# A change to a kernel

A Trainium2 kernel in Tile for eight cores. Each change is traced through the code before it is run; then its result is given, and at the end why.

## The inputs

From the reference program:

~~~python
kernel_name = 'mk_xattn_seq_d2_seqx_r4_44d6f7'
~~~

The reference program's inputs, by name, type and shape, before any split over the cores:

~~~text
x: bfloat16 [2, 512, 320]
ctx_768: bfloat16 [2, 1024, 192]
L0_xattn_Wq: bfloat16 [320, 320]
L0_xattn_Wk: bfloat16 [192, 320]
L0_xattn_Wv: bfloat16 [192, 320]
L0_xattn_Wq_ca: bfloat16 [4, 320]
L0_xattn_Wk_ca: bfloat16 [192, 320]
L0_xattn_Wv_ca: bfloat16 [192, 320]
L0_xattn_Wout: bfloat16 [320, 320]
L0_xattn_b_out: bfloat16 [320]
L1_xattn_n1_g: bfloat16 [320]
L1_xattn_n1_b: bfloat16 [320]
L1_xattn_q1: bfloat16 [320, 320]
L1_xattn_k1: bfloat16 [320, 320]
L1_xattn_v1: bfloat16 [320, 320]
L1_xattn_o1_w: bfloat16 [320, 320]
L1_xattn_o1_b: bfloat16 [320]
L1_xattn_n2_g: bfloat16 [320]
L1_xattn_n2_b: bfloat16 [320]
L1_xattn_q2: bfloat16 [320, 320]
L1_xattn_k2: bfloat16 [192, 320]
L1_xattn_v2: bfloat16 [192, 320]
L1_xattn_o2_w: bfloat16 [320, 320]
L1_xattn_o2_b: bfloat16 [320]
L1_xattn_n3_g: bfloat16 [320]
L1_xattn_n3_b: bfloat16 [320]
L1_xattn_ff_w1: bfloat16 [320, 2560]
L1_xattn_ff_b1: bfloat16 [2560]
L1_xattn_ff_w2: bfloat16 [1280, 320]
L1_xattn_ff_b2: bfloat16 [320]
~~~

## The kernel

This version passes the check below. Parts that the changes do not touch are left out, as marked.

~~~python
import numpy as np
import ml_dtypes
from concourse import bass, mybir
from concourse.kernels.custom_comms.operand import DstId, remote_transfer
from concourse.libnrt import (
    PhysicalAddress,
    get_dma_mask_from_physical,
    logical_to_physical_core_id,
)
BF = mybir.dt.bfloat16
F32 = mybir.dt.float32
ACT = mybir.ActivationFunctionType
ALU = mybir.AluOpType
POOL = mybir.EngineType.Pool
EPS = 1e-5
CW = 51
def input_shard_spec():
    return {}
def _phys(node4):
    return [logical_to_physical_core_id(lg, node4, trn_type="TRN2") for lg in range(128)]
def _bf(a):
    return np.ascontiguousarray(np.asarray(a, np.float32).astype(ml_dtypes.bfloat16))
def _ap(base, *dims):
    return bass.AP(base.tensor, base.offset, [base.ap[0], *[list(d) for d in dims]])
def kernel(tc, ins, outs):
    nc = tc.nc
    out = outs[0]
    V, A, PE, G, SP = nc.vector, nc.scalar, nc.tensor, nc.gpsimd, nc.sync
    I = {k: v for k, v in ins.items()}
# ... lines 30 to 58 left out
    with tc.sbuf_pool(name="yp", bufs=1) as yp, ExitStack() as st:
        wp = st.enter_context(tc.sbuf_pool(name="wp", bufs=1))
        kp = st.enter_context(tc.sbuf_pool(name="kp", bufs=2))
# ... lines 62 to 64 left out
        psM = st.enter_context(tc.psum_pool(name="psM", bufs=2))
        def wt(name, shape, dt=BF):
            return wp.tile(shape, dt, name=name)
# ... lines 68 to 89 left out
        def slc(name, src, p, k):
            t = wt(name, [p, k, 80])
            A.dma_start(out=t[:], in_=src[:, bass.ds(aquad * 80, 80)].rearrange("(c p) n -> p c n", p=p))
            return t
# ... lines 94 to 103 left out
        def ld192(eng, name, src, pad=0):
            t = wt(name, [96, 2, 320 + pad])
            eng.dma_start(out=t[:, :, 0:320], in_=src[:].rearrange("(c p) n -> p c n", p=96))
            return t
        def ld320(eng, name, src, n=320, pad=0):
            t = wt(name, [128, 3, n + pad])
            eng.dma_start(out=t[:, 0:2, 0:n], in_=src[0:256, :].rearrange("(c p) n -> p c n", p=128))
            eng.dma_start(out=t[0:64, 2, 0:n], in_=src[256:320, :])
            G.memset(t[64:128, 2, :], 0.0)
            return t
        def ldrow(eng, name, src, n=320):
            t = wt(name, [64, n])
            eng.dma_start(out=t[:], in_=src[:].unsqueeze(0).to_broadcast([64, n]))
            return t
# ... lines 118 to 143 left out
        o1 = ld320(SP, "o1", W1("o1_w"))
        o1b = ldrow(SP, "o1b", W1("o1_b"))
        q2 = ld320(SP, "q2", W1("q2"), pad=64)
        o2 = ld320(SP, "o2", W1("o2_w"))
        o2b = ldrow(SP, "o2b", W1("o2_b"))
        w1 = wt("w1", [128, 3, 2560])
        w2 = wt("w2", [128, 10, 320])
        def load_ff(after):
            V.tensor_copy(out=w1[0:1, 0:2, 0:1], in_=after)
            V.tensor_copy(out=w2[0:1, 0:2, 0:1], in_=after)
            SP.dma_start(out=w1[:, 0:2, :], in_=W1("ff_w1")[0:256, :].rearrange("(c p) n -> p c n", p=128))
            G.memset(w1[64:128, 2, :], 0.0)
            SP.dma_start(out=w1[0:64, 2, :], in_=W1("ff_w1")[256:320, :])
            SP.dma_start(out=w1[64:65, 2, :], in_=W1("ff_b1")[:].unsqueeze(0))
            SP.dma_start(out=w2[:], in_=W1("ff_w2")[:].rearrange("(c p) n -> p c n", p=128))
        fb2 = ldrow(SP, "fb2", W1("ff_b2"))
        def dup_tail(w):
            kn = w.shape[1]
            if kn == 2:
                G.tensor_copy(out=w[:, :, 320:384], in_=w[:, :, 256:320])
            else:
                G.tensor_copy(out=w[:, :, 320:384], in_=w[:, :, 256:320])
        ones = wt("ones", [128, 64])
# ... lines 167 to 180 left out
        ks = [wt("ks%d" % h, [128, 64, 3]) for h in range(2)]
        hT = [[[wt("hT%d_%d_%d" % (s, h, c), [128, 128 if s == 0 else 64]) for c in range(3)] for h in range(2)] for s in range(3)]
        for h in range(2):
            G.memset(vs[h][:, :, 32:33], 1.0)
            for c in range(3):
                G.memset(hT[0][h][c][:, 64:128], 0.0)
        ypay = [wt("ypay%d" % h, [64, 324]) for h in range(2)]
        for h in range(2):
            G.memset(ypay[h][:, 320:324], 0.0)
        kall = [wt("kall%d" % h, [128, 4, 192]) for h in range(2)]
        vall = [wt("vall%d" % h, [128, 2, 330]) for h in range(2)]
        orv = [wt("orv%d" % h, [64, 384]) for h in range(2)]
        Onp = [wt("Onp%d" % h, [64, 384]) for h in range(2)]
        zp = [wt("zp%d" % h, [64, 384]) for h in range(2)]
        for t in (*orv, *Onp, *zp):
            G.memset(t[:, 320:384], 0.0)
        k2r = wt("k2r", [128, 4, 768])
        v2r = wt("v2r", [128, 4, 660])
        ybuf = yp.tile([128, 8, 324], BF, name="ybuf")
# ... lines 200 to 207 left out
        same = _phys(0) == _phys(1)
        narm = 128 if same else 512
        def peers(arm, dests, per):
            ph = _phys(arm.node_id_4 & 1)
# ... lines 212 to 215 left out
            for d in dests:
# ... lines 217 to 221 left out
                taken |= m
                res.append((DstId(rid=arm.pa.rid, pnc=PhysicalAddress.from_phys(pd).pnc), m))
            return res
        passed = cc.remote_sem_update_broadcast(cc.sems[4]).ins
        def flat(t):
            return t.rearrange("p a b -> p (a b)") if len(t.shape) == 3 else t
        def send_group(sem, per, build, acquire):
            for arm in tc.SwitchCoreId([POOL], n=narm):
                r = arm.logical % 8
                tr = []
                lo = r - r % 4
                for d, (dst, m) in enumerate(peers(arm, range(lo, lo + 4), 4)):
                    es = [e for e in range(16) if m >> e & 1]
                    pieces = build(r % 4, d)
                    n = 4 // len(pieces)
                    for i, (src, to) in enumerate(pieces):
                        mk = sum(1 << e for e in es[n * i : n * i + n])
                        tr.append(remote_transfer(dst_ids=[dst], dma_engine_mask=mk, remote_sem=cc.sems[sem].sem,
                                                  src=src, dst=to))
                cc.remote_dma_fused(tr)
            cc.wait_inc(cc.sems[sem], 16, acquire=acquire)
        def send_kv(h):
            def build(r, d):
                hb = 64 * (r % 2)
                return [(flat(ks[h][:]), kall[h][:, r, :]), (flat(vs[h][:]), vall[h][hb : hb + 64, r // 2, :])]
            send_group(h, 2, build, [kall[h][:], vall[h][:]])
        def send_o(h):
            def build(r, d):
                return [(on0[h][64 * (d % 2) : 64 * (d % 2) + 64, d // 2, :], orv[h][:, r * 80 : (r + 1) * 80])]
            send_group(5 + h, 4, build, [orv[h][:]])
        def send_k2():
            def build(r, d):
                return [(flat(k2o[:]), k2r[:, r, :]), (v2o[:].rearrange("p c t d -> p (c t d)"), v2r[:, r, :])]
            send_group(7, 2, build, [k2r[:], v2r[:]])
        def send_y(h):
            for arm in tc.SwitchCoreId([POOL], n=narm):
                r = arm.logical % 8
                [(dst, m)] = peers(arm, [0], 8)
                cc.remote_dma_fused([
                    remote_transfer(dst_ids=[dst], dma_engine_mask=m, remote_sem=cc.sems[2 + h].sem,
                                    src=ypay[h][:], dst=ybuf[64 * h : 64 * h + 64, r, :])
                ])
                if r == 0:
                    cc.wait_inc(cc.sems[2 + h], 64, acquire=[ybuf[:]])
        def M(shape, dt=F32, name="M"):
            return psM.tile(shape, dt, name="M")
        def dup(base, n, step=160, cnt=64):
            return _ap(base, (step, 2), (1, cnt))
        def mm(o, l, r, start, stop, **kw):
            return PE.matmul(o, lhsT=l, rhs=r, start=start, stop=stop, **kw)
        bank = [None]
        def keep(n=1, w=180):
            for _ in range(n):
                mm(bank[0][:, 330 : 330 + w], zer[:, 0:128], zer[:, 0:w], False, False, skip_group_check=True)
        def newO(n=1):
            O = psO.tile([128, 512], F32, name="O")
            for _ in range(n):
                mm(O[:, :], zer[:, 0:128], zer[:], True, False, skip_group_check=True)
            bank[0] = O
            return O
        nl = [0]
        def rcp(src, p):
            n = int(np.prod(src.shape[1:]))
            r = rall[0:p, nl[0] : nl[0] + n]
            nl[0] += n
            if len(src.shape) == 3:
                r = r.rearrange("p (a b) -> p a b", a=src.shape[1])
            V.reciprocal(out=r, in_=src)
            return r
        KC = ((0, 128), (1, 128), (2, 64))
        pe = tc.manual_schedule(engines={mybir.EngineType.PE})
        st.enter_context(pe)
        class Pipe:
            def __init__(self):
                self.q = []
            def add(self, scores, outputs):
                P = scores()
                self.q.append(lambda: outputs(P))
            def pop(self):
                self.q.pop(0)()
            def push(self, scores, outputs):
                self.add(scores, outputs)
                if len(self.q) > 2:
                    self.pop()
            def flush(self):
                while self.q:
                    self.q.pop(0)()
        pipe = Pipe()
        Oca = newO(9)
        xbT = wt("xbT", [128, 4, 512])
        for c in range(4):
            o, i = xa[:, c, :, 0:40], xb[:, c].rearrange("p (h d) -> p h d", h=8)
            V.tensor_copy(out=o, in_=i)
        xps = [psS.tile([128, 2, 512], F32, name="S")[:, 0].bitcast(BF).rearrange("p (t n) -> p t n", t=2) for _ in range(2)]
# ... lines 316 to 319 left out
        V.tensor_copy(out=xbT[:, 0:2, :], in_=xps[0])
# ... lines 321 to 325 left out
        V.tensor_copy(out=qc[:], in_=ps[:])
        for _ in range(4):
            mm(Oca[:, :], zer[:, 0:128], zer[:], True, False, skip_group_check=True)
        V.tensor_copy(out=wqp[0:40, :, :, 0:40], in_=wqs[0:40].rearrange("p c (h d) -> p c h d", h=2))
        V.tensor_copy(out=wqp[64:104, :, :, 0:40], in_=wqs[64:104].rearrange("p c (h d) -> p c h d", h=2))
        V.tensor_copy(out=wkp[:, :, :, 0:40], in_=wks[:].rearrange("p c (h d) -> p c h d", h=2))
        ctxT = wt("ctxT", [96, 2, 1024])
        def ctx_tr(hf, ks=(0, 1)):
            for k in ks:
                ps = M([96, 512], BF)
                for c in range(4):
                    PE.transpose(ps[:, c * 128 : (c + 1) * 128], ctx[:, hf * 4 + c, 96 * k : 96 * k + 96], ident[:])
                if k == 0 or hf:
                    V.tensor_copy(out=ctxT[:, k, hf * 512 : hf * 512 + 512], in_=ps[:])
                else:
                    A.copy(out=ctxT[:, k, hf * 512 : hf * 512 + 512], in_=ps[:])
        q0T = wt("q0T", [128, 512])
        def q0proj():
            ps = M([128, 512])
            for t in range(4):
                mm(ps[:], wqp[:, t].rearrange("p h d -> p (h d)"), xbT[:, t, :], t == 0, t == 3)
            V.tensor_copy(out=q0T[:], in_=ps[:])
        k0T = wt("k0T", [128, 1024])
        def k0proj(hf):
            ps = M([128, 512])
            for k in range(2):
                mm(ps[:], wkp[:, k].rearrange("p h d -> p (h d)"), ctxT[:, k, hf * 512 : hf * 512 + 512], k == 0, k == 1)
            (V.tensor_copy if hf else A.copy)(out=k0T[:, hf * 512 : hf * 512 + 512], in_=ps[:])
        def v0proj(hf):
            ps = M([128, 4, 80])
            for c in range(4):
                for k in range(2):
                    mm(ps[:, c, :], ctxT[:, k, (hf * 4 + c) * 128 : (hf * 4 + c + 1) * 128], wvs[:, k, :], k == 0, k == 1)
            V.tensor_copy(out=v0a[:, 4 * hf : 4 * hf + 4, :, 0:40], in_=ps[:].rearrange("p c (h d) -> p c h d", h=2))
        S40 = 40.0**-0.5
        Ocav = Oca[0:CW, 0:328].rearrange("p (h d) -> p h d", h=8)
        def ca_scores(g):
            S = psS.tile([128, 2, 512], F32, name="S")
            for c in range(2):
                for t in range(4):
                    for i in range(2):
                        o = (c * 4 + t) * CW
                        r = slice(64 * i, 64 * i + 64)
                        mm(S[:, i, o : o + CW], xbT[r, t, (2 * g + c) * 128 : (2 * g + c + 1) * 128], qc[r, t, :], True, True)
            P = pp.tile([128, 2, 8 * CW], BF, name="Pc")
            A.activation(P[:], S[:, :, 0 : 8 * CW], ACT.Exp, scale=S40)
            return P
        def ca_out(g, P):
            for c in range(2):
                for hd in range(8):
                    o = (c * 4 + hd // 2) * CW
                    mm(Ocav[:, hd, :], P[:, hd % 2, o : o + CW], xa[:, 2 * g + c, hd, 0:41],
                       False, g == 1 and c == 1, skip_group_check=True)
        def norm_ca(O, name):
            rc = rcp(O[:, :, 40], CW)
            hs = wt(name, [CW, 384])
            V.memset(hs[:, 320:384], 0.0)
            V.tensor_tensor(out=hs[:, 0:320].rearrange("p (h d) -> p h d", h=8), in0=O[:, :, 0:40],
                            in1=rc.unsqueeze(2).to_broadcast([CW, 8, 40]), op=ALU.mult)
            return hs
        ctx_tr(0)
        Pc0 = ca_scores(0)
# ... lines 388 to 394 left out
        def l0_scores(h, g):
            S = psS.tile([128, 2, 512], F32, name="S")
            for c in range(2):
                for hd in range(2):
                    mm(S[:, hd, c * 256 : (c + 1) * 256], k0T[64 * hd : 64 * hd + 64, (2 * g + c) * 128 : (2 * g + c + 1) * 128],
                       q0v[64 * hd : 64 * hd + 64, :, h, :], True, True)
            P = pp.tile([128, 2, 512], BF, name="P")
            A.activation(P[:], S[:], ACT.Exp, scale=S40)
            return P
        def l0_out(h, g, P):
            if O0[h] is None:
                Oh = newO()
                O0[h] = Oh[:, 0:164].rearrange("p (a b d) -> p a b d", a=2, b=2)
            n = 128 if g < 2 else 127
            for c in range(2):
                for b in range(2):
                    for hd in range(2):
                        mm(O0[h][:, b, hd, :], P[0:n, hd, c * 256 + b * 128 : c * 256 + b * 128 + 128], v0a[0:n, 2 * g + c, hd, :],
                           False, g == 3 and c == 1, skip_group_check=True)
            if g == 3:
                l0_done(h)
        def l0_group(h, g):
            pipe.add(lambda: l0_scores(h, g), lambda P: l0_out(h, g, P))
        def l0_done(h):
            rc = rcp(O0[h][:, :, :, 40], 128)
            V.tensor_tensor(out=on0[h][:].rearrange("p b (h d) -> p b h d", h=2), in0=O0[h][:, :, :, 0:40],
                            in1=rc.unsqueeze(3).to_broadcast([128, 2, 2, 40]), op=ALU.mult)
            send_o(h)
        def tr64(src):
            ps = M([128, 3, 64], BF)
            for c in range(3):
                PE.transpose(ps[:, c, :], src[:, c * 128 : (c + 1) * 128], ident[0:64, 0:64])
            OT = kp.tile([128, 3, 64], BF, name="OT")
            V.tensor_copy(out=OT[:], in_=ps[:])
            return OT
        def o_norm(O, npair, d, h):
            rc = rcp(O[:, :, 2 * d], 128)
            On = Onp[h][:, 0:320].rearrange("p (t i d) -> p t i d", t=npair, i=2)
            for i in range(2):
                sl = slice(64 * i, 64 * i + 64)
                V.tensor_tensor(out=On[:, :, i, :], in0=O[sl, :, i * d : (i + 1) * d],
                                in1=rc[sl].unsqueeze(2).to_broadcast([64, npair, d]), op=ALU.mult)
            return tr64(Onp[h])
        def newX():
            return psO.tile([128, 512], F32, name="O")[0:64, 0:320]
        def o_proj(OT, w, resid, name, h, bnext):
            ps = M([64, 320])
            for c in range(3):
                mm(ps[:], OT[:, c, :], w[:, c, :], c == 0, c == 2)
            x = wt("%s%d" % (name, h), [64, 320], F32)
            V.tensor_tensor(out=x[:], in0=ps[:], in1=resid, op=ALU.add)
            xn = wt("%s%dn" % (name, h), [64, 320], F32)
            return x, xn, bnext
        def resid_next(x, xn, bnext):
            G.tensor_tensor(out=xn[:], in0=x[:], in1=bnext[:], op=ALU.add)
        def stats(x):
            bs = kp.tile([64, 6], F32, name="bs")
            V.bn_stats(out=bs[:], in_=x)
            ag = kp.tile([64, 2], F32, name="ag")
            V.bn_aggr(out=ag[:], in_=bs[:])
            rs = kp.tile([64, 1], F32, name="rs")
            ve = kp.tile([64, 1], F32, name="ve")
            V.tensor_scalar(out=ve[:], in0=ag[:, 1:2], scalar1=EPS, scalar2=None, op0=ALU.add)
            G.tensor_tensor(out=rs[:], in0=ve[:], in1=nhalf[:], op=ALU.pow)
            return ag, rs
        def centred(x, ag, rs, h):
            V.tensor_scalar(out=zp[h][:, 0:320], in0=x, scalar1=ag[:, 0:1], scalar2=rs[:], op0=ALU.subtract, op1=ALU.mult)
        def turned(h):
            ps = M([128, 2, 64], BF)
            pb = M([128, 64], BF)
            tp = (ps[:, 0, :], pb[:], ps[:, 1, :])
            for c in range(3):
                PE.transpose(tp[c], zp[h][:, c * 128 : (c + 1) * 128], ident[0:64, 0:64])
            return tp
        def affine(tp, s, h):
            for c in range(3):
                g, b = lnT[:, c, 2 * s : 2 * s + 1], lnT[:, c, 2 * s + 1 : 2 * s + 2]
                o = hT[s][h][c][:, 0:64]
                if c == 1:
                    A.activation(o, tp[c], ACT.Identity, scale=g, bias=b)
                else:
                    V.tensor_scalar(out=o, in0=tp[c], scalar1=g, scalar2=b, op0=ALU.mult, op1=ALU.add)
            if s:
                keep(3)
            return hT[s][h]
        def scaled(x, ag, rs, s, h):
            centred(x, ag, rs, h)
            return affine(turned(h), s, h)
        def lnorm(x, s, h):
            return scaled(x, *stats(x), s, h)
        def qkT(w, hs, ps=None):
            ps = M([128, 3, 64]) if ps is None else ps
            for u in range(3):
                for c in range(3):
                    mm(ps[:, u, :], w[:, c, 128 * u : 128 * u + 128], hs[c][:, 0:64], c == 0, c == 2)
            return ps
        def qbd(ps, act=False):
            qb = kp.tile([128, 3, 4, 64], BF, name="qb")
            if act:
                for j in range(4):
                    A.activation(qb[:, :, j, :], ps[:], ACT.Identity, scale=mask[:, j : j + 1])
                return qb
            qt = kp.tile([128, 3, 64], BF, name="qt")
            V.tensor_copy(out=qt[:], in_=ps[:])
            for j in range(4):
                V.tensor_scalar(out=qb[:, :, j, :], in0=qt[:], scalar1=mask[:, j : j + 1], scalar2=None, op0=ALU.mult)
            return qb
        def l1_main(O, qb, kfn, vfn, after=None):
            def scores():
                S = psS.tile([128, 2, 512], F32, name="S")
                for u in range(2):
                    for j in range(2):
                        mm(S[:, j, u * 256 : (u + 1) * 256], kfn(64 * j, u),
                           qb()[64 * j : 64 * j + 64, u].rearrange("p s q -> p (s q)"), True, True)
                P = pp.tile([128, 2, 512], BF, name="P")
                A.activation(P[:], S[:], ACT.Exp, scale=0.25)
                return P
            def outputs(P):
                for j in range(2):
                    for u in range(2):
                        for s in range(2):
                            o = u * 256 + s * 128
                            p = 4 * u + 2 * j + s
                            mm(O()[:, p, :], P[:, j, o : o + 128], vfn(p), False, False, skip_group_check=True)
                keep(2)
            pipe.push(scores, outputs)
        def l1_tail(O, qb, kfns, vfns, last):
            n = len(kfns)
            w = 256 * (n // 2)
            def scores():
                S = psS.tile([128, 2, 512], F32, name="S")
                for c in range(n):
                    b = 64 * (c % 2)
                    mm(S[:, c % 2, (c // 2) * 256 : (c // 2) * 256 + 256], kfns[c](b, 2),
                       qb()[b : b + 64, 2].rearrange("p s q -> p (s q)"), True, True)
                P = pp.tile([128, 2, 512], BF, name="P")
                A.activation(P[:, :, 0:w], S[:, :, 0:w], ACT.Exp, scale=0.25)
                return P
            def outputs(P):
                for c in range(n):
                    for s in range(2):
                        o = (c // 2) * 256 + s * 128
                        mm(O()[:, 8 + s, :], P[:, c % 2, o : o + 128], vfns[c](8 + s), False, last and c == n - 1,
                           skip_group_check=True)
                keep(2)
            pipe.push(scores, outputs)
        tok = [_ap(ctxT[:, k, 4 * 128 + 127 : 4 * 128 + 128], (128, 4)) for k in range(2)]
        def tok_bd():
            t = wt("tokbd", [128, 2, 3, 8, 4])
            ps = M([128, 2, 3, 4])
            for i, w in enumerate((wkca, wvca)):
                for c in range(3):
                    for k in range(2):
                        mm(ps[:, i, c, :], w[:, k, 128 * c : 128 * c + 128], tok[k], k == 0, k == 1)
            for c in range(3):
                mk = mask[:, 6 + 8 * c : 14 + 8 * c].unsqueeze(1).unsqueeze(3).to_broadcast([128, 2, 8, 4])
                V.tensor_tensor(out=t[:, :, c], in0=ps[:, :, c].unsqueeze(2).to_broadcast([128, 2, 8, 4]), in1=mk, op=ALU.mult)
            return t
        X1, QB1 = [None, None], [None, None]
        def chainA(h):
            OT = tr64(orv[h])
            yield
            x1 = newX()
            mm(x1, P2T[:, 64 * h : 64 * h + 64], caU[:, h, :], True, False)
            for c in range(3):
                mm(x1, OT[:, c, :], wout[:, c, :], False, c == 2)
            yield
            ar = stats(x1)
            yield
            centred(x1, *ar, h)
            yield
            tp = turned(h)
            yield
            hs = affine(tp, 0, h)
            yield
            pk = qkT(k1, hs)
            V.tensor_copy(out=ks[h][:].rearrange("p q u -> p u q"), in_=pk[:])
            ps = psS.tile([128, 2, 512], F32, name="S")[:, 0, 0:320]
            for c in range(3):
                mm(ps, hs[c][:], v1[:, c, :], c == 0, c == 2)
            A.copy(out=vs[h][:, :, 0:32], in_=ps[0:64].rearrange("p (t d) -> p t d", t=10))
            send_kv(h)
            yield
            ps = psS.tile([128, 2, 512], F32, name="S")[:, 0, 0:192].rearrange("p (u q) -> p u q", u=3) if h == 0 else None
            QB1[h] = qbd(qkT(q1, hs, ps), h == 0)
            yield
            X1[h] = wt("x1n%d" % h, [64, 320], F32)
            V.tensor_tensor(out=X1[h][:], in0=x1, in1=o1b[:], op=ALU.add)
            yield
        def step(g, n=1):
            for _ in range(n):
                next(g, None)
        def k2v2():
            dup_tail(k2)
            ctoT = wt("ctoT", [96, 2, 256])
            ps = psS.tile([128, 2, 512], F32, name="S")[0:96, 0].bitcast(BF)[:, 0:512].rearrange("p (k n) -> p k n", k=2)
            for k in range(2):
                for c in range(2):
                    PE.transpose(ps[:, k, c * 128 : c * 128 + 128], ctxo[:, c, 96 * k : 96 * k + 96], ident[:])
            A.copy(out=ctoT[:], in_=ps)
            yield
            S = psS.tile([128, 2, 512], F32, name="S")
            for u in range(3):
                for k in range(2):
                    mm(S[:, u // 2, (u % 2) * 256 : (u % 2) * 256 + 256], k2[:, k, 128 * u : 128 * u + 128], ctoT[:, k, :],
                       k == 0, k == 1)
            A.copy(out=k2o[:].rearrange("p u n -> p (u n)"), in_=S[:].rearrange("p a b -> p (a b)")[:, 0:768])
            yield
            S = psS.tile([128, 2, 512], F32, name="S")
            for c in range(2):
                for k in range(2):
                    mm(S[:, c, 0:320], ctoT[:, k, c * 128 : (c + 1) * 128], v2[:, k, :], k == 0, k == 1)
            A.copy(out=v2o[:, :, :, 0:32], in_=S[:, :, 0:320].rearrange("p c (t d) -> p c t d", t=10))
            yield
        cA = [chainA(0), chainA(1)]
        kv = k2v2()
        O1 = [None, None]
        dve = st.enter_context(ExitStack())
        dve.enter_context(tc.manual_schedule(engines={mybir.EngineType.DVE}))
        P2T = wt("P2T", [128, 128])
        G.memset(P2T[:], 0.0)
        G.memset(P2T[32:33, :], 1.0)
        G.tensor_copy(out=P2T[64:128, :].rearrange("p (h q) -> p h q", h=2),
                      in_=ident[64:128, 64:128].unsqueeze(1).to_broadcast([64, 2, 64]))
        lnT = wt("lnT", [128, 3, 6], F32)
        V.memset(lnT[64:128, 2, :], 0.0)
        V.memset(lnT[64:65, 2, 5:6], 1.0)
        dup_tail(k1)
        dup_tail(q1)
        l0_group(0, 0)
        ctx_tr(1)
        l0_group(0, 1)
        ca_out(0, Pc0)
        k0proj(1)
        l0_group(1, 0)
        ca_out(1, Pc1)
        cahs = norm_ca(Ocav, "cahs1")
        pipe.pop()
        l0_group(0, 2)
        v0proj(1)
        bd = tok_bd()
        pipe.pop()
        l0_group(0, 3)
        caT = wt("caT", [128, 3, CW])
        ps = M([128, 3, 64], BF)
        for c in range(3):
            PE.transpose(ps[:, c, 0:CW], cahs[:, c * 128 : c * 128 + 128], ident[0:CW, 0:CW])
        V.tensor_copy(out=caT[:], in_=ps[:, :, 0:CW])
# ... lines 643 to 649 left out
        V.tensor_copy(out=q2T[:], in_=ps[:])
# ... lines 651 to 658 left out
        P2s = wt("P2s", [CW, 8], F32)
        V.tensor_reduce(out=P2s[:], in_=P2[:], axis=mybir.AxisListType.X, op=ALU.add)
        rc = rcp(P2s[:], CW)
        P2n = wt("P2n", [CW, 32])
        V.tensor_tensor(out=P2n[:].rearrange("p (h t) -> p h t", h=8), in0=P2[:],
                        in1=rc.unsqueeze(2).to_broadcast([CW, 8, 4]), op=ALU.mult)
        ps = M([128, 3, 6], BF)
        for c, n in KC:
            PE.transpose(ps[0:n, c, :], lnv[:, c * 128 : c * 128 + n], ident[0:6, 0:6])
        V.tensor_copy(out=lnT[:, 0:2, :], in_=ps[:, 0:2, :])
        V.tensor_copy(out=lnT[0:64, 2, :], in_=ps[0:64, 2, :])
        l0_group(1, 3)
        ps = M([32, 320])
        for c in range(3):
            mm(ps[:], bd[:, 1, c].rearrange("p h t -> p (h t)"), wout[:, c, :], c == 0, c == 2)
        V.tensor_copy(out=caU[0:32, 0, :], in_=ps[:])
        A.copy(out=caU[0:32, 1, :], in_=ps[:])
        pipe.pop()
        pipe.pop()
        ps = M([32, 128])
        mm(ps[:], P2n[:], gt[:], True, True)
        V.tensor_copy(out=P2T[0:32, :], in_=ps[:])
        pipe.pop()
        step(kv)
        step(cA[0], 3)
        step(kv)
        step(cA[1], 2)
        step(cA[0])
        step(kv)
        step(cA[0])
        step(cA[1])
        step(cA[0])
        step(cA[1])
        step(cA[0])
        step(cA[1], 2)
        step(cA[0])
        step(cA[1])
        step(cA[0])
        dve.close()
        def newO1(h):
            O1[h] = newO()[:, 0:330].rearrange("p (t d) -> p t d", t=10)
        def kself(kh, c):
            def f(base, u):
                return _ap(kall[kh][base : base + 64, 2 * c, u : u + 1], (3, 128))
            return f
        def vself(kh, c):
            return lambda p: vall[kh][:, c, p * 33 : (p + 1) * 33]
        def selftail(qh, kh, last):
            l1_tail(lambda: O1[qh], lambda: QB1[qh], [kself(kh, c) for c in range(2)], [vself(kh, c) for c in range(2)], last)
        def selfpart(qh, kh, last, mid=lambda: None):
            for c in range(2):
                l1_main(lambda: O1[qh], lambda: QB1[qh], kself(kh, c), vself(kh, c))
                mid()
            selftail(qh, kh, last)
        l1_main(lambda: O1[0], lambda: QB1[0], kself(0, 0), vself(0, 0))
        newO1(0)
        step(cA[1])
        l1_main(lambda: O1[0], lambda: QB1[0], kself(0, 1), vself(0, 1))
        selftail(0, 0, False)
        send_k2()
        step(cA[1])
        newO1(1)
        selfpart(0, 1, True)
        def chainB(h):
            OT = o_norm(O1[h], 10, 16, h)
            keep(3)
            x2, *nx = o_proj(OT, o1, X1[h][:], "x2", h, o2b)
            keep(4)
            yield
            hs = lnorm(x2[:], 1, h)
            resid_next(x2, *nx)
            yield
            QB2[h] = qbd(qkT(q2, hs))
            X2[h] = nx[0]
            yield
        dup_tail(q2)
        X2, QB2 = [None, None], [None, None]
        cB = [chainB(0), chainB(1)]
        O, qb = lambda: O1[1], lambda: QB1[1]
        l1_main(O, qb, kself(0, 0), vself(0, 0))
        l1_main(O, qb, kself(0, 1), vself(0, 1))
        step(cB[0])
        selftail(1, 0, False)
        l1_main(O, qb, kself(1, 0), vself(1, 0))
        l1_main(O, qb, kself(1, 1), vself(1, 1))
        step(cB[0], 2)
        selftail(1, 1, True)
        pipe.flush()
        load_ff(QB2[0][0:1, 0:2, 0, 0:1])
        def kx(c):
            def f(base, u):
                return k2r[base : base + 64, c // 2, u * 256 + (c % 2) * 128 : u * 256 + (c % 2) * 128 + 128]
            return f
        def vx(c):
            return lambda p: v2r[:, c // 2, (c % 2) * 330 + p * 33 : (c % 2) * 330 + (p + 1) * 33]
        O2 = [None, None]
        def cross(h, g, c):
            if O2[h] is None:
                O2[h] = newO()[:, 0:330].rearrange("p (t d) -> p t d", t=10)
            O, qb = lambda: O2[h], lambda: QB2[h]
            if c < 4:
                l1_main(O, qb, kx(4 * g + c), vx(4 * g + c))
            else:
                cs = range(4 * g, 4 * g + 4)
                l1_tail(O, qb, [kx(c) for c in cs], [vx(c) for c in cs], g == 1)
        X3, H3 = [None, None], [None, None]
        def chainC(h):
            OT = o_norm(O2[h], 10, 16, h)
            keep(3)
            x3, *nx = o_proj(OT, o2, X2[h][:], "x3", h, fb2)
            keep(4 if h == 0 else 12)
            yield
            H3[h] = lnorm(x3[:], 2, h)
            resid_next(x3, *nx)
            X3[h] = nx[0]
            yield
        def ff(h):
            hs = H3[h]
            def proj(part, off):
                ps = psS.tile([128, 2, 512], F32, name="S")
                f = ps[:, 0, 0:320]
                for i in range(5):
                    u = 5 * part + i
                    for c in range(3):
                        mm(f[:, i * 64 : (i + 1) * 64], w1[:, c, off + u * 128 : off + (u + 1) * 128], hs[c][:], c == 0, c == 2)
                return f
            y = M([64, 320])
            prs = []
            for part in range(2):
                g = proj(part, 1280)
                ge = kp.tile([128, 320], BF, name="ge")
                A.activation(ge[:], g, ACT.Gelu)
                a = proj(part, 0)
                pr = kp.tile([128, 320], BF, name="pr")
                V.tensor_tensor(out=pr[:], in0=a, in1=ge[:], op=ALU.mult)
                prs.append(pr)
            for part in range(2):
                for i in range(5):
                    u = 5 * part + i
                    mm(y[:], prs[part][:, i * 64 : (i + 1) * 64], w2[:, u, :], u == 0, u == 9)
            if h == 0:
                check_sums()
            V.tensor_tensor(out=ypay[h][:, 0:320], in0=y[:], in1=X3[h][:], op=ALU.add)
            send_y(h)
        def store(h):
            SP.dma_start(out=out[:].flatten_outer_dims().rearrange("(r a p) f -> a p r f", r=8, a=2)[h],
                         in_=ybuf[64 * h : 64 * h + 64, :, 0:320])
        def check_sums():
            ok = wt("okf", [128, 64], F32)
            cnt = wt("okc", [128, 1])
            V.tensor_scalar(out=ok[:], in0=rall[:], scalar1=1e-30, scalar2=None, op0=ALU.is_gt)
            V.scalar_tensor_tensor(out=ok[:], in0=rall[:], scalar=1e20, in1=ok[:], op0=ALU.is_lt, op1=ALU.mult)
            with nc.allow_low_precision("counts up to 64 are exact in bf16"):
                V.tensor_reduce(out=cnt[:], in_=ok[:], axis=mybir.AxisListType.X, op=ALU.add)
            ps = M([64, 1])
            mm(ps[:], ones[:], cnt[:], True, True)
            V.tensor_scalar(out=ypay[0][:, 320:321], in0=ps[:], scalar1=128.0 * 64, scalar2=None, op0=ALU.not_equal)
        cC = [chainC(0), chainC(1)]
        step(cB[1])
        for g in range(2):
            for c in range(5):
                cross(0, g, c)
                if g == 0 and c in (2, 3):
                    step(cB[1])
        for c in range(5):
            cross(1, 0, c)
            if c in (1, 4):
                step(cC[0])
        for c in range(5):
            cross(1, 1, c)
        pipe.flush()
        step(cC[1], 1)
        ff(0)
        store(0)
        flag = yp.tile([1, 1], mybir.dt.int32, name="flag")
        fl = yp.tile([1, 8], mybir.dt.float32, name="fl")
        G.tensor_copy(out=fl[:], in_=ybuf[0:1, :, 320:321].rearrange("p r o -> p (r o)"))
        for n in (4, 2, 1):
            G.tensor_tensor(out=fl[:, 0:n], in0=fl[:, 0:n], in1=fl[:, n : 2 * n], op=ALU.add)
        G.tensor_copy(out=flag[:], in_=fl[:, 0:1])
        step(cC[1], 9)
        ff(1)
        tc.no_sync_barrier()
        bad = nc.values_load(flag[0:1, 0:1])
        cc.wait_inc(cc.sems[4], passed.remote_sem_inc(), acquire=[ybuf[:]])
        st.close()
        with tc.If(bad == 0, preferred_fallthrough_block=False) as fine:
            store(1)
        with fine.Else():
            _guarded(tc, I, out, c_id, c_id320, c_g192)
def _guarded(tc, I, out, c_id, c_id320, c_g192):
    nc = tc.nc
    V, A, PE, G, SP = nc.vector, nc.scalar, nc.tensor, nc.gpsimd, nc.sync
    W0 = lambda n: I["L0_xattn_" + n]
    W1 = lambda n: I["L1_xattn_" + n]
    X = mybir.AxisListType.X
    def chunks(n):
        return [(i, min(128, n - 128 * i)) for i in range((n + 127) // 128)]
    with (
        tc.sbuf_pool(name="gw", bufs=1) as gw,
        tc.sbuf_pool(name="gk", bufs=1) as gk,
        tc.psum_pool(name="gS", bufs=1) as gS,
        tc.psum_pool(name="gM", bufs=2) as gM,
    ):
        def wt(name, shape, dt=BF):
            return gw.tile(shape, dt, name="g_" + name)
        def kt(name, shape, dt=BF):
            return gk.tile(shape, dt, name="g_" + name)
        def M(shape, dt=F32):
            return gM.tile(shape, dt, name="g_M")
        def mm(o, l, r, start, stop):
            PE.matmul(o, lhsT=l, rhs=r, start=start, stop=stop)
        ident = wt("ident", [128, 128])
        SP.dma_start(out=ident[:], in_=c_id[:, :])
        def row(name, src):
            t = wt(name, [128, 320])
            SP.dma_start(out=t[:], in_=src[:].unsqueeze(0).to_broadcast([128, 320]))
            return t
        def transposed(dst, src, k):
            for c, n in chunks(k):
                for t in range(src.shape[1]):
                    ps = M([128, 128], BF)
                    PE.transpose(ps[0:n, :], src[:, t, c * 128 : c * 128 + n], ident[:])
                    V.tensor_copy(out=dst[0:n, c, t * 128 : (t + 1) * 128], in_=ps[0:n, :])
        def weight(t, src):
            for c, n in chunks(src.shape[0]):
                SP.dma_start(out=t[0:n, c, :], in_=src[c * 128 : c * 128 + n, :])
            return t
        def attention(acc, xq, kq, wq, xk, kk, wk, wv, nk, d, wo):
            scale = float(d) ** -0.5
            with tc.For_i(0, 320, d) as o:
# ... lines 890 to 914 left out
                for t in range(4):
                    S = gS.tile([128, 1024], F32, name="g_S")
# ... lines 917 to 920 left out
                    V.tensor_reduce(out=mx[:], in_=S[:, 0:nk], axis=X, op=ALU.max)
                    V.tensor_scalar(out=mx[:], in0=mx[:], scalar1=-scale, scalar2=None, op0=ALU.mult)
                    P = kt("P", [128, 1024])
                    A.activation(P[:, 0:nk], S[:, 0:nk], ACT.Exp, scale=scale, bias=mx[:, 0:1])
                    l = kt("l", [128, 1], F32)
                    V.tensor_reduce(out=l[:], in_=P[:, 0:nk], axis=X, op=ALU.add)
                    V.reciprocal(out=l[:], in_=l[:])
                    PT = kt("PT", [128, 8, 128])
                    js = chunks(nk)
                    for j, m in js:
                        ps = M([128, 128], BF)
                        PE.transpose(ps[0:m, :], P[:, 128 * j : 128 * j + m], ident[:])
                        V.tensor_copy(out=PT[0:m, j, :], in_=ps[0:m, :])
                    O = M([128, d])
                    for j, m in js:
                        mm(O[:], PT[0:m, j, :], v[0:m, j, :], j == 0, j == len(js) - 1)
                    On = kt("On", [128, d])
                    V.tensor_scalar(out=On[:], in0=O[:], scalar1=l[:, 0:1], scalar2=None, op0=ALU.mult)
                    ps = M([d, 128], BF)
                    PE.transpose(ps[:], On[:], ident[:])
                    OT = kt("OT", [d, 128])
                    V.tensor_copy(out=OT[:], in_=ps[:])
                    y = M([128, 320])
                    mm(y[:], OT[:], to[:], True, True)
                    V.tensor_tensor(out=acc[:, t, :], in0=y[:], in1=acc[:, t, :], op=ALU.add)
        x = wt("x", [128, 4, 320], F32)
        xh = wt("xh", [128, 4, 320])
# ... lines 948 to 954 left out
        w1 = weight(wt("w1", [128, 3, 2560]), W1("ff_w1"))
        w2 = weight(wt("w2", [128, 10, 320]), W1("ff_w2"))
        b1 = wt("b1", [20, 128])
        SP.dma_start(out=b1[:], in_=W1("ff_b1")[:].rearrange("(u p) -> u p", p=128))
        ps = M([128, 20], BF)
        PE.transpose(ps[:], b1[:], ident[0:20, 0:20])
        b1T = wt("b1T", [128, 20], F32)
        V.tensor_copy(out=b1T[:], in_=ps[:])
        pr = wt("pr", [128, 10, 512])
        half = wt("half", [128, 1], F32)
        V.memset(half[:], -0.5)
        bs = [row("b%d" % i, s) for i, s in enumerate((W0("b_out"), W1("o1_b"), W1("o2_b"), W1("ff_b2")))]
        ln = [(row("g%d" % i, W1("n%d_g" % i)), row("h%d" % i, W1("n%d_b" % i))) for i in (1, 2, 3)]
        def add(i):
            V.tensor_tensor(out=x[:], in0=x[:], in1=acc[:], op=ALU.add)
            V.tensor_tensor(out=x[:], in0=x[:], in1=bs[i][:].unsqueeze(1).to_broadcast([128, 4, 320]), op=ALU.add)
        def lnorm(i):
            for t in range(4):
                s = kt("s", [128, 6], F32)
                V.bn_stats(out=s[:], in_=x[:, t, :])
                ag = kt("ag", [128, 2], F32)
                V.bn_aggr(out=ag[:], in_=s[:])
                V.tensor_scalar(out=ag[:, 1:2], in0=ag[:, 1:2], scalar1=EPS, scalar2=None, op0=ALU.add)
                rs = kt("rs", [128, 1], F32)
                G.tensor_tensor(out=rs[:], in0=ag[:, 1:2], in1=half[:], op=ALU.pow)
                z = kt("z", [128, 320], F32)
                V.tensor_scalar(out=z[:], in0=x[:, t, :], scalar1=ag[:, 0:1], scalar2=rs[:, 0:1], op0=ALU.subtract, op1=ALU.mult)
                V.tensor_tensor(out=z[:], in0=z[:], in1=ln[i][0][:], op=ALU.mult)
                V.tensor_tensor(out=xh[:, t, :], in0=z[:], in1=ln[i][1][:], op=ALU.add)
            transposed(xT, xh[:], 320)
        xf, of = (t[:].flatten_outer_dims().rearrange("(b t p) d -> b p t d", b=2, t=4) for t in (I["x"], out))
        cf = I["ctx_768"]
        for b in range(2):
# ... lines 988 to 998 left out
            attention(acc, catq, 4, W0("Wq_ca"), xT, 320, c_id320, c_id320, 512, 40, W0("Wq"))
            cqT = wt("cqT", [128, 3, 512]) if b == 0 else cqT
            V.tensor_copy(out=xh[:], in_=acc[:])
            transposed(cqT, xh[:], 320)
            V.memset(acc[:], 0.0)
            attention(acc, cqT, 320, c_id320, tokT, 192, W0("Wk_ca"), W0("Wv_ca"), 4, 40, W0("Wout"))
            attention(acc, xT, 320, W0("Wq"), ctxT, 192, W0("Wk"), W0("Wv"), 1020, 40, W0("Wout"))
            add(0)
            lnorm(0)
            V.memset(acc[:], 0.0)
            attention(acc, xT, 320, W1("q1"), xT, 320, W1("k1"), W1("v1"), 512, 16, W1("o1_w"))
            add(1)
            lnorm(1)
            V.memset(acc[:], 0.0)
            attention(acc, xT, 320, W1("q2"), ctxT, 192, W1("k2"), W1("v2"), 1024, 16, W1("o2_w"))
            add(2)
            lnorm(2)
            for u in range(10):
                a, g = M([128, 512]), M([128, 512])
                for ps, o in ((g, 10 + u), (a, u)):
                    for c, n in chunks(320):
                        mm(ps[:], w1[0:n, c, o * 128 : (o + 1) * 128], xT[0:n, c, :], c == 0, c == 2)
                ge = kt("ge", [128, 512])
                A.activation(ge[:], g[:], ACT.Gelu, bias=b1T[:, 10 + u : 11 + u])
                V.scalar_tensor_tensor(out=pr[:, u, :], in0=a[:], scalar=b1T[:, u : u + 1], in1=ge[:], op0=ALU.add, op1=ALU.mult)
            for t in range(4):
                y = M([128, 320])
                for u in range(10):
                    mm(y[:], pr[:, u, 128 * t : 128 * t + 128], w2[:, u, :], u == 0, u == 9)
                V.tensor_copy(out=acc[:, t, :], in_=y[:])
            add(3)
            V.tensor_copy(out=xh[:], in_=x[:])
            SP.dma_start(out=of[b], in_=xh[:])
~~~

## The check

Each version is built for the chip and then run in the instruction-level simulator with its race detector on. The run must end, and the outputs must be finite and agree with the reference within bounds. A version can fail by a data race, a semaphore race, a deadlock, NaN or inf, wrong values, a read of memory that it has not written, or a refusal by the build. The simulator fills memory that was never written with NaN and refuses most reads of bytes that still belong to an earlier tile. Tile gives a tile its slot at its first write; tiles of one tag take their slots in the order in which the code first writes them, while other ready work may be reordered; a deadlock over slots is found when the kernel is built.

## Change 1, to the kernel above

~~~diff
--- before.py
+++ after.py
@@ -434,7 +434,6 @@
                 sl = slice(64 * i, 64 * i + 64)
                 V.tensor_tensor(out=On[:, :, i, :], in0=O[sl, :, i * d : (i + 1) * d],
                                 in1=rc[sl].unsqueeze(2).to_broadcast([64, npair, d]), op=ALU.mult)
-            return tr64(Onp[h])
         def newX():
             return psO.tile([128, 512], F32, name="O")[0:64, 0:320]
         def o_proj(OT, w, resid, name, h, bnext):
@@ -606,6 +605,8 @@
                     mm(S[:, c, 0:320], ctoT[:, k, c * 128 : (c + 1) * 128], v2[:, k, :], k == 0, k == 1)
             A.copy(out=v2o[:, :, :, 0:32], in_=S[:, :, 0:320].rearrange("p c (t d) -> p c t d", t=10))
             yield
+        def newO1(h):
+            O1[h] = newO()[:, 0:330].rearrange("p (t d) -> p t d", t=10)
         cA = [chainA(0), chainA(1)]
         kv = k2v2()
         O1 = [None, None]
@@ -694,9 +695,10 @@
         step(cA[0])
         step(cA[1])
         step(cA[0])
+        step(cA[1])
+        step(cA[1])
+        newO1(0)
         dve.close()
-        def newO1(h):
-            O1[h] = newO()[:, 0:330].rearrange("p (t d) -> p t d", t=10)
         def kself(kh, c):
             def f(base, u):
                 return _ap(kall[kh][base : base + 64, 2 * c, u : u + 1], (3, 128))
@@ -711,26 +713,34 @@
                 mid()
             selftail(qh, kh, last)
         l1_main(lambda: O1[0], lambda: QB1[0], kself(0, 0), vself(0, 0))
-        newO1(0)
-        step(cA[1])
+        newO1(1)
         l1_main(lambda: O1[0], lambda: QB1[0], kself(0, 1), vself(0, 1))
         selftail(0, 0, False)
         send_k2()
-        step(cA[1])
-        newO1(1)
         selfpart(0, 1, True)
+        def chain(h, O, s, w, resid, bnext, after):
+            o_norm(O[h], 10, 16, h)
+            yield
+            OT = tr64(Onp[h])
+            yield
+            x, *nx = o_proj(OT, w, resid(), "x%d_" % s, h, bnext)
+            yield
+            ar = stats(x[:])
+            yield
+            centred(x[:], *ar, h)
+            yield
+            tp = turned(h)
+            yield
+            hs = affine(tp, s, h)
+            yield
+            resid_next(x, *nx)
+            after(hs, nx[0])
+            yield
         def chainB(h):
-            OT = o_norm(O1[h], 10, 16, h)
-            keep(3)
-            x2, *nx = o_proj(OT, o1, X1[h][:], "x2", h, o2b)
-            keep(4)
-            yield
-            hs = lnorm(x2[:], 1, h)
-            resid_next(x2, *nx)
-            yield
-            QB2[h] = qbd(qkT(q2, hs))
-            X2[h] = nx[0]
-            yield
+            def after(hs, xn):
+                QB2[h] = qbd(qkT(q2, hs))
+                X2[h] = xn
+            return chain(h, O1, 1, o1, lambda: X1[h][:], o2b, after)
         dup_tail(q2)
         X2, QB2 = [None, None], [None, None]
         cB = [chainB(0), chainB(1)]
@@ -740,10 +750,15 @@
         step(cB[0])
         selftail(1, 0, False)
         l1_main(O, qb, kself(1, 0), vself(1, 0))
+        step(cB[0])
         l1_main(O, qb, kself(1, 1), vself(1, 1))
         step(cB[0], 2)
         selftail(1, 1, True)
+        step(cB[0])
         pipe.flush()
+        step(cB[1])
+        keep(4)
+        step(cB[0], 3)
         load_ff(QB2[0][0:1, 0:2, 0, 0:1])
         def kx(c):
             def f(base, u):
@@ -763,15 +778,9 @@
                 l1_tail(O, qb, [kx(c) for c in cs], [vx(c) for c in cs], g == 1)
         X3, H3 = [None, None], [None, None]
         def chainC(h):
-            OT = o_norm(O2[h], 10, 16, h)
-            keep(3)
-            x3, *nx = o_proj(OT, o2, X2[h][:], "x3", h, fb2)
-            keep(4 if h == 0 else 12)
-            yield
-            H3[h] = lnorm(x3[:], 2, h)
-            resid_next(x3, *nx)
-            X3[h] = nx[0]
-            yield
+            def after(hs, xn):
+                H3[h], X3[h] = hs, xn
+            return chain(h, O2, 2, o2, lambda: X2[h][:], fb2, after)
         def ff(h):
             hs = H3[h]
             def proj(part, off):
@@ -782,23 +791,33 @@
                     for c in range(3):
                         mm(f[:, i * 64 : (i + 1) * 64], w1[:, c, off + u * 128 : off + (u + 1) * 128], hs[c][:], c == 0, c == 2)
                 return f
-            y = M([64, 320])
-            prs = []
-            for part in range(2):
+            def gated(a, ge):
+                pr = kp.tile([128, 320], BF, name="pr")
+                V.tensor_tensor(out=pr[:], in0=a, in1=ge[:], op=ALU.mult)
+                return pr
+            def gelu(part):
                 g = proj(part, 1280)
                 ge = kp.tile([128, 320], BF, name="ge")
                 A.activation(ge[:], g, ACT.Gelu)
-                a = proj(part, 0)
-                pr = kp.tile([128, 320], BF, name="pr")
-                V.tensor_tensor(out=pr[:], in0=a, in1=ge[:], op=ALU.mult)
-                prs.append(pr)
-            for part in range(2):
+                return ge
+            ge = gelu(0)
+            yield
+            pr0 = gated(proj(0, 0), ge)
+            yield
+            ge = gelu(1)
+            yield
+            pr1 = gated(proj(1, 0), ge)
+            yield
+            y = newX()
+            for part, pr in enumerate((pr0, pr1)):
                 for i in range(5):
                     u = 5 * part + i
-                    mm(y[:], prs[part][:, i * 64 : (i + 1) * 64], w2[:, u, :], u == 0, u == 9)
+                    mm(y, pr[:, i * 64 : (i + 1) * 64], w2[:, u, :], u == 0, u == 9)
+                if part == 0:
+                    yield
             if h == 0:
                 check_sums()
-            V.tensor_tensor(out=ypay[h][:, 0:320], in0=y[:], in1=X3[h][:], op=ALU.add)
+            V.tensor_tensor(out=ypay[h][:, 0:320], in0=y, in1=X3[h][:], op=ALU.add)
             send_y(h)
         def store(h):
             SP.dma_start(out=out[:].flatten_outer_dims().rearrange("(r a p) f -> a p r f", r=8, a=2)[h],
@@ -814,21 +833,29 @@
             mm(ps[:], ones[:], cnt[:], True, True)
             V.tensor_scalar(out=ypay[0][:, 320:321], in0=ps[:], scalar1=128.0 * 64, scalar2=None, op0=ALU.not_equal)
         cC = [chainC(0), chainC(1)]
-        step(cB[1])
+        F = [ff(0), ff(1)]
+        sB = {0: 1, 1: 2, 2: 1, 3: 2, 4: 1}
         for g in range(2):
             for c in range(5):
                 cross(0, g, c)
-                if g == 0 and c in (2, 3):
-                    step(cB[1])
-        for c in range(5):
-            cross(1, 0, c)
-            if c in (1, 4):
-                step(cC[0])
-        for c in range(5):
-            cross(1, 1, c)
+                if g == 0:
+                    step(cB[1], sB[c])
+        sC = {1: 1, 2: 1, 3: 2, 4: 1, 5: 2, 6: 1}
+        for g in range(2):
+            for c in range(5):
+                cross(1, g, c)
+                step(cC[0], sC.get(5 * g + c, 0))
         pipe.flush()
-        step(cC[1], 1)
-        ff(0)
+        step(cC[1])
+        step(F[0])
+        step(cC[1])
+        step(F[0])
+        step(cC[1], 2)
+        step(F[0], 2)
+        step(cC[1])
+        step(F[0])
+        step(cC[1], 2)
+        step(F[0])
         store(0)
         flag = yp.tile([1, 1], mybir.dt.int32, name="flag")
         fl = yp.tile([1, 8], mybir.dt.float32, name="fl")
@@ -836,8 +863,8 @@
         for n in (4, 2, 1):
             G.tensor_tensor(out=fl[:, 0:n], in0=fl[:, 0:n], in1=fl[:, n : 2 * n], op=ALU.add)
         G.tensor_copy(out=flag[:], in_=fl[:, 0:1])
-        step(cC[1], 9)
-        ff(1)
+        step(cC[1])
+        step(F[1], 9)
         tc.no_sync_barrier()
         bad = nc.values_load(flag[0:1, 0:1])
         cc.wait_inc(cc.sems[4], passed.remote_sem_inc(), acquire=[ybuf[:]])
~~~

### Trace

1. The hunks in order.
   - `o_norm` loses `return tr64(Onp[h])`. It now ends after writing `Onp[h]`.
   - `newO1` moves above `cA`; it uses tag "O" of `psO`.
   - Two `step(cA[1])` and `newO1(0)` move in front of `dve.close()`.
   - `newO1(1)` moves to just after the first `l1_main`.
   - `chain` replaces the bodies of `chainB` and `chainC`: eight pieces, `x` tiles renamed "x1_0" and so on, explicit `keep` calls dropped, `resid_next` after `affine`.
   - Steps of `cB[0]` and `cB[1]` are respread around `pipe.flush()`, with one `keep(4)`.
   - `ff` becomes a generator. `y` moves from tag "M" to tag "O" through `newX()`.
   - The final loops use `sB`, `sC` and `F`.

2. Are all pieces of `chainA` run? It has nine: transpose, x1, stats, centred, turned, affine, k/v with `send_kv`, QB1, X1. `cA[0]` gets 3 and then six single steps, which is 9. `cA[1]` gets 2+1+1+2+1 = 7 and the two new ones, which is 9. So `QB1[1]` and `X1[1]` exist before `dve.close()`, earlier than before.

3. Does moving pieces 8 and 9 of `cA[1]` into the manual DVE region form a cycle? Piece 8 on Vector copies from `qkT(q1, hs)`, whose matmuls sit earlier on PE than the first `l1_main` and need only `hT[0][1]` and `q1`. Piece 9 reads `x1` and `o1b`. Neither needs a received buffer or later PE work, so both queues advance.

4. Tag "O" slots, in first-write order: Oca, O0[0], O0[1], x1(0), x1(1), O1[0], O1[1], O2[0], O2[1], y(0), y(1). The count of buffers is in a left-out line; take two as the tightest reading that the old sequence allows (x1(0) and x1(1) lived together, as did O1[0] and O1[1]).
   - O1[0] follows x1(0), whose last reader is `X1[0]` in piece 9 of `cA[0]`, already issued.
   - O1[1] follows x1(1), whose last reader is `X1[1]`, now issued before `newO1(0)`.
   - O2[0] follows O1[0], read last by piece 1 of `cB[0]`.
   - O2[1] follows O1[1], read by piece 1 of `cB[1]`, run after the flush and before `cross`.
   - y(0) follows O2[0], read by piece 1 of `cC[0]`.
   - y(1) follows O2[1], read by piece 1 of `cC[1]`.
   Each release precedes the claim in code order.

5. Does `keep` write a bank after its slot has gone to another tile? `bank[0]` is the last `newO`. After `newO1(1)` it is O1[1]; the added `keep(4)` and the `keep(3)` in `cB[0]`'s affine run before `cross(0,0,0)` changes it to O2[0]. It becomes O2[1] at `cross(1,0,0)`. The last use is `keep(3)` in the affine of `cC[1]`, piece 7, before `step(F[1], 9)` writes y(1). y(0) lies in the other slot, the one that O2[0] had, while `keep` goes on writing O2[1], since `newX` does not touch `bank[0]`. So an open accumulation in y(0), across the yield after part 0, shares no bank with that `keep`. The first matmul of y(0), start True, clears only its own bank's bits.

6. `keep(4)` directly follows `step(cB[1])`, whose `o_norm` reads O1[1] on Vector while PE would write columns 330 to 509 of that bank. Is this a PSUM collision? Same tile and same bank on two engines: Tile serialises that pair. The written columns gain zeros, and the values that `o_norm` reads are in columns 0 to 329.

7. Is any normalisation traced before deferred outputs are popped? `push` leaves two entries queued.
   - For `cB[0]`: six pushes for h=0, two for h=1, so six popped; all O1[0] outputs are in.
   - For `cB[1]`: after `pipe.flush()`.
   - For `cC[0]`: first step at index 1 of the second loop, after 12 pushes, so 10 popped; exactly the ten O2[0] groups.
   - For `cC[1]`: after the second flush.
   No read is early.

8. Step totals for `chain`, eight pieces.
   - `cB[0]`: 1+1+2+1+3 = 8, complete before `load_ff(QB2[0]...)`.
   - `cB[1]`: 1 and then 1+2+1+2+1 = 8, complete at c=4 of g=0, before `cross(1,...)` reads `QB2[1]`.
   - `cC[0]`: 1+1+2+1+2+1 = 8, at index 6; `H3[0]` and `X3[0]` are set before `step(F[0])`.
   - `cC[1]`: 1+1+2+1+2+1 = 8, the last just before `F[1]`.
   `hs = H3[h]` in `ff` runs at the first `next`, so it does not see None.

9. `ff` has five yields (ge0, pr0, ge1, pr1, y part 0) and a final piece. `F[0]` gets 1+1+2+1+1 = 6, so `send_y(0)` is traced before `store(0)`. `F[1]` gets 9; `next(g, None)` absorbs the surplus.

10. Tag "M" has two buffers, and `turned` holds both until `affine`. Does another M tile come between? `cB[0]` does turned and affine within one `step(...,3)`; `cB[1]` at c=3 with 2; `cC[0]` at index 5 with 2; `cC[1]` in its second `step(cC[1], 2)`. Nothing intervenes. `check_sums` takes M afterwards, and `y` no longer occupies an M slot.

11. Tags of `kp`, two buffers each. OT is written in piece 2 and read in piece 3. `ag` and `rs` cross one yield, with no other `stats` between. `pr0` and `pr1` are exactly two, and those of `F[1]` reuse slots after y(0)'s matmuls. QB2[0] reuses QB1[0]'s slot after the six h=0 score groups; QB2[1] reuses QB1[1]'s after its six. Score tile S in `ff` is consumed by Gelu or `gated` within the same piece.

12. New names and moved reads. `resid` is a lambda evaluated in piece 3, when `X1[h]` or `X2[h]` is set; `X2[0]` dates from `cB[0]`'s last piece. `xn` is written by `resid_next` on GpSimd just before `after` stores it. `Onp[h]` is written in piece 1 and transposed in piece 2, with no other user of that h between; the same holds for `zp[h]`. Names such as "x1_0n" do not equal "x1n0". Sizes match the old "x20" family, so SBUF does not grow.

13. Operands of `V.tensor_tensor(..., in0=y, in1=X3[h][:])`: one PSUM input, one SBUF input, SBUF output. The Trainium skill's PSUM page allows Vector at most one tensor input from PSUM, and this keeps to it. y is 64 partitions by 320 fp32, inside one bank.

14. Cross-core order: `send_kv(1)`, `send_k2`, `send_y(0)` and `send_y(1)` keep their relative order. Piece 4 of `cC[1]`, with its GpSimd `pow`, now precedes `send_y(0)`; it needs nothing from that send. Core 0's wait for `sems[2]` needs the eight first-half sends, none of which depends on work after the wait. `check_sums` still follows every `rcp`, the last being piece 1 of `cC[1]`, so the sum of 128*64 is unaffected.

15. Weighing. No step found a fault. The riskiest new access is y in the "O" pool while `keep` still targets `bank[0]`; it is closed by `bank[0]` being O2[1] and by `step(F[1], 9)` coming after the last `step(cC[1])`. The remaining doubt is in the left-out pool sizes. The forecast is that the check is passed.

Verdict before the run: it passes the check (chance of passing: 87 in 100).

### Result

The version passed the check.

## Why change 1 passed

A near version deadlocked:

~~~text
concourse.bass_interp.DeadlockException: Deadlock detected!
Tile M_4183 (needed by I-4185, InstMatmult from kernel.py::466) is waiting for a slot of tag 'M' (without tag= or offset=, a tile's tag is its name) of pool 'psM' (bufs=2); all of that tag's slots are held by M_4176, M_4182.
If the tiles on a line above must be live at the same time, raise bufs= for their tag or give some of them another tag.
Core 0, ins I-4186, InstMatmult from kernel.py::466 deadlocked waiting for instruction I-4185, InstMatmult from kernel.py::466 to start in instruction I-4186
[cut]
~~~

From that version to this one:

~~~diff
--- before.py
+++ after.py
@@ -809,14 +809,14 @@
             pr1 = gated(proj(1, 0), ge)
             yield
-            y = M([64, 320])
+            y = newX()
             for part, pr in enumerate((pr0, pr1)):
                 for i in range(5):
                     u = 5 * part + i
-                    mm(y[:], pr[:, i * 64 : (i + 1) * 64], w2[:, u, :], u == 0, u == 9)
+                    mm(y, pr[:, i * 64 : (i + 1) * 64], w2[:, u, :], u == 0, u == 9)
                 if part == 0:
                     yield
             if h == 0:
                 check_sums()
-            V.tensor_tensor(out=ypay[h][:, 0:320], in0=y[:], in1=X3[h][:], op=ALU.add)
+            V.tensor_tensor(out=ypay[h][:, 0:320], in0=y, in1=X3[h][:], op=ALU.add)
             send_y(h)
         def store(h):
~~~

The easiest place to break is the two-slot tag "M". In `ff`, `y` stays open over the `yield` after part 0. In the final schedule `F[0]` runs that piece between piece 5 of `cC[1]` and its `step(cC[1], 2)`, which runs `turned` and `affine`. `turned` asks for two M tiles, `ps` and `pb`, both read only in `affine`.

In the near version `y = M([64, 320])` held one slot. `ps` took the other, and `pb` needed a third. `y` is freed only after its part-1 matmuls, which follow the transposes in the manual PE order, and after the Vector add that reads their result. So PE waited on itself. The message fits: M_4183 waits while M_4176 and M_4182 hold both slots of `psM` (bufs=2). By their order these are likely `pb`, `y` and `ps`; the message does not name them.

`y = newX()` moves the open accumulator to tag "O", where `O2[0]` was last read by `o_norm` of `cC[0]`, long before. `turned` then has both M slots, and `check_sums` takes one only after `affine` has read them. The deciding rule, two slots per tag held until the last access, comes from the message together with the code's `bufs=2`.

On a chip. No chip run of this version is shown, and a pass in the simulator leaves that open.

The trace in hindsight. Step 10 decided it: `turned` takes both M slots, and "`y` no longer occupies an M slot". It did not spell out that an M-tagged `y` would be held over `step(cC[1], 2)`, and step 15 ranked `keep` against `bank[0]` as riskier. The step counts (9 and 9, four chains of 8, 6 for `F[0]`) and the pops (six and ten) recount correctly. Step 4 rested on the left-out buffer count of `psO`, and step 7 takes the pipe as empty before layer 1, which left-out lines decide. The pass settles that the O slots are claimed without a cycle and that no normalisation reads early, in the simulator.

To carry over. When a generator holds a PSUM accumulator open across a yield under a fixed PE order, count the slots its tag must give to whatever the schedule runs before the generator resumes, including helpers that take two at once.
